# A change to a kernel

A Trainium2 kernel in raw Bass. Each change is traced through the code before it is run; then its result is given, and at the end why.

## The inputs

From the reference program:

~~~python
kernel_name = 'mk_cond_seq_d2_seqx_r8_93f5f1'
~~~

The reference program's inputs, by name, type and shape:

~~~text
x: float32 [32, 128, 128]
cond_2048: float32 [32, 256]
mask_BxS_ik0: int32 [32, 128]
mask_BxSx1_fk1: float32 [32, 128, 1]
L0_cond_norm_scale: float32 [128]
L0_cond_norm_bias: float32 [128]
L0_cond_Wq: float32 [128, 128]
L0_cond_bq: float32 [128]
L0_cond_Wk: float32 [128, 128]
L0_cond_bk: float32 [128]
L0_cond_Wv: float32 [128, 128]
L0_cond_bv: float32 [128]
L0_cond_film_emb_W: float32 [256, 256]
L0_cond_film_emb_b: float32 [256]
L0_cond_film_norm_scale: float32 [128]
L0_cond_film_norm_bias: float32 [128]
L0_cond_film_out_W: float32 [128, 128]
L0_cond_film_out_b: float32 [128]
L1_cond_ln_w: float32 [128]
L1_cond_ln_b: float32 [128]
L1_cond_Wq: float32 [128, 128]
L1_cond_bq: float32 [128]
L1_cond_Wk: float32 [128, 128]
L1_cond_bk: float32 [128]
L1_cond_Wv: float32 [128, 128]
L1_cond_bv: float32 [128]
L1_cond_W_emb: float32 [256, 256]
L1_cond_b_emb: float32 [256]
L1_cond_ln2_w: float32 [128]
L1_cond_ln2_b: float32 [128]
L1_cond_W_out: float32 [128, 128]
L1_cond_b_out: float32 [128]
~~~

## The kernel

This version passes the check below. Parts that the changes do not touch are left out, as marked.

~~~python
from contextlib import ExitStack
import concourse.bass as bass
from concourse import mybir
F32 = mybir.dt.float32
F16 = mybir.dt.float16
BF16 = mybir.dt.bfloat16
I32 = mybir.dt.int32
ALU = mybir.AluOpType
ACT = mybir.ActivationFunctionType
AX = mybir.AxisListType
NSEQ, T, D, E = 32, 128, 128, 256
HEADS = (16, 8)
G = 4
SPL = NSEQ // G
NSTEP = 2 * SPL
EPS = 1e-5
Q, K, V, O = range(4)
NV = 10
V_G1, V_B1, V_BS, V_BT, V_G2, V_B2 = range(4, NV)
def cond_attention(nc, x, cond, mask0, mask1, vectors, weights, emb_w, out):
    ctx = ExitStack()
    with ctx:
        def sb(name, shape, dt=F32):
            return ctx.enter_context(nc.sbuf_tensor(name, shape, dt))
        def two(name, shape, dt=F32):
            return [sb(f"{name}{p}", shape, dt) for p in (0, 1)]
        def sem(name):
            return ctx.enter_context(nc.semaphore(name))
        ident = sb("ident", [128, 128])
# ... lines 30 to 39 left out
        w_lo = sb("w_lo", [128, 2, 3, 128], F16)
        w_emb = sb("w_emb", [128, 2, 2, 256])
        vec_rows = sb("vec_rows", [2 * NV, 128])
        vec_cols = sb("vec_cols", [128, 2 * NV])
        bias_row = sb("bias_row", [1, 2, 512])
        shift_rep = sb("shift_rep", [128, 2, 4])
        bias_hi = sb("bias_hi", [4, 2, 512], F16)
        bias_lo = sb("bias_lo", [4, 2, 512], F16)
        bias_part = sb("bias_part", [4, 2, 512], F16)
        bias2 = sb("bias2", [4, 2, 4, 128], F16)
        k_rows = sb("k_rows", [4, 2, 128], F16)
        ones_34 = sb("ones_34", [4, 1])
        mask_rows = sb("mask_rows", [4, NSTEP * G * T], BF16)
        bq_col = sb("bq_col", [128, 2])
        cond_sb = sb("cond_sb", [NSEQ, E])
        cond_half = sb("cond_half", [NSEQ, E])
        cond_tanh = sb("cond_tanh", [NSEQ, E])
        cond_silu = sb("cond_silu", [NSEQ, E])
        cond_t = sb("cond_t", [128, 2, NSEQ])
# ... lines 59 to 61 left out
        n_valid = sb("n_valid", [NSEQ, 3])
        valid0 = sb("valid0", [NSEQ, T])
        mterm1 = sb("mterm1", [NSEQ, T])
        mparts = sb("mparts", [NSEQ, 3, T], BF16)
        valid = sb("valid", [128, 2 * NSEQ])
        film_1s = sb("film_1s", [128, 2 * NSEQ])
        film_2s = sb("film_2s", [128, 2 * NSEQ])
# ... lines 69 to 72 left out
        x_now = two("x_now", [128, G, 128])
        x_sums = two("x_sums", [128, G, 6])
        x_stat = two("x_stat", [128, G, 2])
        x_adj = two("x_adj", [128, 2, G])
# ... lines 77 to 92 left out
        y_sb = two("y_sb", [128, 512])
        y_sums = two("y_sums", [128, G, 6])
        y_stat = two("y_stat", [128, G, 2])
# ... lines 96 to 101 left out
        bank = [ctx.enter_context(nc.psum_tensor(f"bank{b}", [128, 512], F32)) for b in range(8)]
        b_xt, b_q, b_k, b_v, b_kv, b_y0, b_y1, b_out = bank
        b_y = (b_y0, b_y1)
        x_copied = [sem(f"x_copied{i}") for i in (0, 1)]
        x_in = [sem(f"x_in{i}") for i in range(4)]
        x_now_in = [sem(f"x_now_in{i}") for i in (0, 1)]
        w_in = [sem(f"w_in{l}") for l in (0, 1)]
        vec_in, emb_in, cond_in, mask_in, brow_in, mrow_in = (
            sem(n) for n in ("vec_in", "emb_in", "cond_in", "mask_in", "brow_in", "mrow_in"))
# ... lines 111 to 113 left out
        R = {n: sem("r_" + n) for n in setup.split()}
        RL = {n: [sem(f"r_{n}{l}") for l in (0, 1)]
# ... lines 116 to 118 left out
        S = {n: sem("s_" + n) for n in names.split()}
        AHEAD = {n: 1 for n in "ekt ek kv at y qrsum ynorm ysums ystat yadj".split()}
        AHEAD.update({n: 2 for n in "yrstd z zt u th h out res".split()})
        def wait(eng, name, value):
            if isinstance(value, int) and value <= 0:
                return
            eng.wait_ge(S[name], value + AHEAD.get(name, 0))
        def wait_apart(eng, *pairs):
            on_register = [(name, eng.lower_val(value + AHEAD.get(name, 0))) for name, value in pairs
                           if not isinstance(value, int)]
            for name, value in pairs:
                if isinstance(value, int):
                    wait(eng, name, value)
            if on_register:
                eng.wait_ge(R["ones"], 1)
            for name, value in on_register:
                eng.wait_ge(S[name], value)
        def bodies(eng, body, late_setup=None):
            def single(t):
                body(t, t // 2, t % 2, *[(s // SPL if 0 <= s < NSTEP else None) for s in (t + 1, t, t - 1, t - 2)])
            single(0)
            if late_setup is not None:
                late_setup()
            single(1)
            with eng.Fori(0, SPL // 2 - 1) as pair:
                for j in (0, 1):
                    body(pair * 2 + (2 + j), pair + 1, j, 0, 0, 0, 0)
            for t in (SPL, SPL + 1):
                single(t)
            with eng.Fori(0, SPL // 2 - 2) as pair:
                for j in (0, 1):
                    body(pair * 2 + (SPL + 2 + j), pair + (SPL // 2 + 1), j, 1, 1, 1, 1)
            for t in range(NSTEP - 2, NSTEP + 2):
                single(t)
        def cols(t, n):
            return bass.ds(t * n, n)
        def one(i):
            return slice(i * 128, (i + 1) * 128)
        def flat(ap):
            return ap.rearrange("p b d -> p (b d)")
        def by_seq(ap):
            return ap.rearrange("p (b d) -> p b d", b=G)
        block = ctx.enter_context(nc.Block())
        @block.sync
        def _(sp):
            def load_x(dst, g, n, s):
                sp.dma_start(dst, x[g * G:(g + n) * G].rearrange("b t d -> t b d")).then_inc(s, 16)
            load_x(x_now[0][:, :, :], 0, 1, x_now_in[0])
            sp.dma_start(w_raw[:, 0], weights[:, 0]).then_inc(w_in[0], 16)
            load_x(x_now[1][:, :, :], 1, 1, x_now_in[1])
            for name, n in AHEAD.items():
                sp.sem_inc(S[name], n)
            for i in range(3):
                load_x(xs[:, i * G:(i + 1) * G, :], i, 1, x_in[i])
            sp.dma_start(w_raw[:, 1], weights[:, 1]).then_inc(w_in[1], 16)
            load_x(xs[:, 3 * G:NSEQ, :], 3, SPL - 3, x_in[3])
            def copy(s, p, *written):
                wait_apart(sp, ("xsums", s - 1), ("xnorm", s - 1), *written)
                sp.dma_start(x_now[p][:, :, :], xs[:, cols(s, G), :]).then_inc(x_copied[p], 16)
            for i in (2, 3):
                sp.wait_ge(x_in[i], 16)
                copy(i, i % 2)
            with sp.Fori(0, SPL // 2 - 2) as pair:
                for j in (0, 1):
                    copy(pair * 2 + (4 + j), j)
            with sp.Fori(0, SPL // 2) as pair:
                for j in (0, 1):
                    copy(pair * 2 + (SPL + j), j, ("res", pair * 2 + (1 + j)))
            with sp.Fori(0, SPL // 2) as pair:
                for j in (0, 1):
                    wait_apart(sp, ("res", pair * 2 + (SPL + 1 + j)))
                    sp.dma_start(out[bass.ds((pair * 2 + j) * G, G)].rearrange("b t d -> t b d"),
                                 xs[:, cols(pair * 2 + (SPL + j), G), :]).then_inc(S["dout"], 16)
            sp.wait_ge(S["dout"], 16 * SPL)
        @block.gpsimd
        def _(pool):
            made = [0]
            def step(ins):
                made[0] += 1
                ins.then_inc(R["pool_link"], 1)
                pool.wait_ge(R["pool_link"], made[0])
# ... lines 200 to 204 left out
            nc.gpsimd.tensor_copy(ident16[:], ident[:]).then_inc(R["ident"], 1)
            def shapes(l):
                h, dh = HEADS[l], 128 // HEADS[l]
                step(nc.gpsimd.affine_select(out=head_of[l][:], in_=ones[:, 0:h], pattern=[[-dh, h]], base=0,
                                             channel_multiplier=1, compare_op=ALU.is_ge, fill=0.0))
                step(nc.gpsimd.affine_select(out=head_of[l][:], in_=head_of[l][:], pattern=[[dh, h]], base=dh - 1,
                                             channel_multiplier=-1, compare_op=ALU.is_ge, fill=0.0))
                step(nc.gpsimd.affine_select(out=spread[l][:], in_=ones[0:G * h, :], pattern=[[1, 512]], base=0,
                                             channel_multiplier=-dh, compare_op=ALU.is_ge, fill=0.0))
                step(nc.gpsimd.affine_select(out=spread[l][:], in_=spread[l][:], pattern=[[-1, 512]], base=dh - 1,
                                             channel_multiplier=dh, compare_op=ALU.is_ge, fill=0.0))
                step(nc.gpsimd.tensor_copy(same_head[l][:, :].rearrange("c (h e) -> c h e", h=h),
                                           head_of[l][:, :].unsqueeze(2).broadcast_to([128, h, dh])))
                step(nc.gpsimd.tensor_copy(attn[l][0][:, :, 128:128 + h],
                                           head_of[l][:, :].unsqueeze(1).broadcast_to([128, G, h])))
                nc.gpsimd.tensor_copy(attn[l][1][:, :, 128:128 + h],
                                      head_of[l][:, :].unsqueeze(1).broadcast_to([128, G, h])
                                      ).then_inc(R[f"shapes{l}"], 1)
            def rstd(name, adj, rstd_, s):
                wait(pool, name + "adj", s + 1)
                nc.gpsimd.tensor_tensor(rstd_[:, :], adj[:, 1, :], neg_half[:, :], ALU.pow).then_inc(
                    S[name + "rstd"], 1)
            def norm(name, src, adj, rstd_, dst, s, done, *free):
                wait_apart(pool, (name + "rstd", s + 1), *free)
                for i in range(G):
                    last = nc.gpsimd.tensor_scalar(dst[:, i, :], src[:, i, :], adj[:, 0, i:i + 1], rstd_[:, i:i + 1],
                                                   ALU.add, ALU.mult)
                last.then_inc(S[done], 1)
            rstd("x", x_adj[0], x_rstd[0], 0)
            norm("x", x_now[0], x_adj[0], x_rstd[0], xn[0], 0, "xnorm")
            shapes(0)
            def body(t, m, p, n, a, b, c):
                q = 1 - p
                if c is not None:
                    rstd("y", y_adj[p], y_rstd[p], t - 2)
                    norm("y", by_seq(y_sb[p][:, :]), y_adj[p], y_rstd[p], yn[p], t - 2, "z",
                         ("zt", t - 3 if isinstance(t, int) else t - 2))
                if n is not None:
                    rstd("x", x_adj[q], x_rstd[q], t + 1)
                    norm("x", x_now[q], x_adj[q], x_rstd[q], xn[q], t + 1, "xnorm", ("xt", t))
                if a is not None:
                    wait_apart(pool, ("krsum", t + 1), ("ekt", t - 1))
                    for i in range(G):
                        last = nc.gpsimd.tensor_scalar(ekn_t[p][:, one(i)], ek_t[p][:, one(i)],
                                                       k_rsum[p][:, i:i + 1], 1.0, ALU.mult, ALU.mult)
                    last.then_inc(S["ekn"], 1)
            bodies(pool, body, lambda: shapes(1))
        @block.vector
        def _(dve):
            made = [0]
            def step(ins):
                made[0] += 1
                ins.then_inc(R["dve_link"], 1)
                dve.wait_ge(R["dve_link"], made[0])
            def stats(name, src, sums, stat, s, between=None):
                for i in range(G):
                    last = nc.vector.bn_stats(sums[:, i, :], src(i))
                last.then_inc(S[name + "sums"], 1)
                if between is not None:
                    between()
                wait_apart(dve, (name + "sums", s + 1))
                for i in range(G):
                    last = nc.vector.bn_aggr(stat[:, i, :], sums[:, i, :])
                last.then_inc(S[name + "stat"], 1)
            def vec(l, v):
                return vec_cols[:, l * NV + v:l * NV + v + 1]
            def weights_of(l):
                dve.wait_ge(R["ones"], 1)
                dve.wait_ge(w_in[l], 16)
                nc.vector.tensor_scalar(w_gain[:, l], w_raw[:, l, 0:3], vec(l, V_G1), 1.0, ALU.mult,
                                        ALU.mult).then_inc(RL["w_gain"][l], 1)
                nc.vector.tensor_scalar(shift_rep[:, l, :], ones[:, 0:4], vec(l, V_B1), 1.0, ALU.mult,
                                        ALU.mult).then_inc(RL["shift"][l], 1)
                dve.wait_ge(RL["w_hi"][l], 1)
                nc.vector.tensor_tensor(w_lo[:, l], w_gain[:, l], w_hi[:, l], ALU.subtract).then_inc(RL["w_lo"][l], 1)
            def biases_of(l, ps, ps_bq):
                dve.wait_ge(RL["bias_ps"][l], 1)
                step(nc.vector.tensor_copy(bias_hi[:, l], ps[0:4, :]))
                nc.vector.tensor_tensor(bias_lo[:, l], ps[0:4, :], bias_hi[:, l], ALU.subtract)
                step(nc.vector.tensor_scalar(bias_part[:, l], bias_hi[:, l], ident[0:4, 0:1], 1.0, ALU.mult, ALU.mult))
                step(nc.vector.scalar_tensor_tensor(out=bias2[:, l].rearrange("r n d -> r (n d)"), in0=bias_lo[:, l],
                                                    scalar=ident[0:4, 1:2], in1=bias_part[:, l], op0=ALU.mult,
                                                    op1=ALU.add))
                nc.vector.tensor_scalar(k_rows[:, l], bias2[:, l, K], ones_34[:, 0:1], 1.0, ALU.add, ALU.mult)
                nc.vector.tensor_tensor(bq_col[:, l:l + 1], ps_bq, vec(l, Q), ALU.add).then_inc(RL["biases"][l], 1)
            nc.vector.memset(ones16[:, :], 1.0).then_inc(R["ones16"], 1)
            nc.vector.memset(mask_rows[:, :], 1.0).then_inc(R["mask_ones"], 1)
            dve.wait_ge(R["cols_ps"], 1)
            nc.vector.tensor_copy(vec_cols[:, :], b_xt[:, 0:2 * NV]).then_inc(R["cols"], 1)
            dve.wait_ge(x_now_in[0], 16)
            stats("x", lambda i: x_now[0][:, i, :], x_sums[0], x_stat[0], 0)
            dve.wait_ge(R["cols"], 1)
            weights_of(0)
            dve.wait_ge(mask_in, 32)
            nc.vector.tensor_scalar(mparts[:, 0, :], mask0_i[:, :], 1, -3.0e38, ALU.is_equal, ALU.mult)
            nc.vector.tensor_scalar(mterm1[:, :], mask1_f[:, :], -1.0, 1.0, ALU.mult, ALU.add)
            step(nc.vector.tensor_scalar(valid_raw[:, :], mask0_i[:, :], 1, 1.0, ALU.not_equal, ALU.mult))
            nc.vector.tensor_scalar(mparts[:, 1, :], mterm1[:, :], -999424.0, 1.0, ALU.mult, ALU.mult)
            nc.vector.tensor_scalar(mparts[:, 2, :], mterm1[:, :], -576.0, 1.0, ALU.mult,
                                    ALU.mult).then_inc(R["mask_parts"], 1)
            step(nc.vector.tensor_reduce(n_valid[:, 0:1], valid_raw[:, :], AX.X, ALU.add))
            step(nc.vector.reciprocal(n_valid[:, 1:2], n_valid[:, 0:1]))
            step(nc.vector.tensor_scalar(n_valid[:, 2:3], n_valid[:, 1:2], 0.0, 1.0, ALU.mult, ALU.mult))
            nc.vector.tensor_scalar(valid0[:, :], valid_raw[:, :], n_valid[:, 2:3], None, ALU.add
                                    ).then_inc(R["valid0"], 1)
            dve.wait_ge(R["ident"], 1)
            nc.vector.tensor_tensor(ones_34[:, :], ident[0:4, 2:3], ident[0:4, 3:4], ALU.add)
            biases_of(0, b_q, b_v[:, 0:1])
            dve.wait_ge(R["valid_ps"], 1)
            nc.vector.tensor_copy(valid[:, :], b_kv[:, 0:2 * NSEQ]).then_inc(R["valid_cols"], 1)
            def late_setup():
                weights_of(1)
                dve.wait_ge(cond_in, 16)
                nc.vector.tensor_scalar(cond_half[:, :], cond_sb[:, :], 0.5, 1.0, ALU.mult, ALU.mult
                                        ).then_inc(R["cond_half"], 1)
                biases_of(1, b_kv, b_y1[:, 0:1])
                dve.wait_ge(R["cond_tanh"], 1)
                nc.vector.scalar_tensor_tensor(out=cond_silu[:, :], in0=cond_tanh[:, :], scalar=1.0,
                                               in1=cond_half[:, :], op0=ALU.add, op1=ALU.mult
                                               ).then_inc(R["cond_silu"], 1)
                dve.wait_ge(R["cond_ps"], 1)
                nc.vector.tensor_copy(cond_t[:, :, :], b_out[:, 0:64].rearrange("c (k b) -> c k b", k=2)
                                      ).then_inc(R["cond_cols"], 1)
                dve.wait_ge(R["film_ps"], 1)
                for l in (0, 1):
                    film = slice(l * NSEQ, (l + 1) * NSEQ)
                    sc, sh = b_y0[:, l * 64:l * 64 + 32], b_y0[:, l * 64 + 32:l * 64 + 64]
                    step(nc.vector.tensor_scalar(film_1s[:, film], sc, vec(l, V_BS), 1.0, ALU.add, ALU.add))
                    nc.vector.tensor_scalar(film_a[:, film], film_1s[:, film], vec(l, V_G2), 0.5, ALU.mult, ALU.mult)
                    step(nc.vector.tensor_scalar(film_2s[:, film], film_1s[:, film], vec(l, V_B2), 1.0,
                                                 ALU.mult, ALU.mult))
                    step(nc.vector.scalar_tensor_tensor(out=film_3s[:, film], in0=sh, scalar=vec(l, V_BT),
                                                        in1=film_2s[:, film], op0=ALU.add, op1=ALU.add))
                    last = nc.vector.tensor_scalar(film_b[:, film], film_3s[:, film], 0.5, 1.0, ALU.mult, ALU.mult)
                last.then_inc(R["film"], 1)
            def body(t, m, p, n, a, b, c):
                q = 1 - p
                if n is not None:
                    if isinstance(t, int) and t == 0:
                        dve.wait_ge(x_now_in[1], 16)
                    else:
                        dve.wait_ge(x_copied[q], (m + p) * 16)
                    if not (isinstance(t, int) and t == 0):
                        wait(dve, "xadj", t)
                    stats("x", lambda i: x_now[q][:, i, :], x_sums[q], x_stat[q], t + 1)
                if a is not None:
                    wait(dve, "xh", t + 1)
                    wait(dve, "qc", t - 1)
                    nc.vector.tensor_tensor(xl_t[p][:, :], b_xt[:, :], xh_t[p][:, :], ALU.subtract
                                            ).then_inc(S["xl"], 1)
                if b is not None:
                    wait(dve, "kv", t)
                    wait(dve, "y", t - 2 if isinstance(t, int) else t - 1)
                    nc.vector.tensor_tensor(attn[b][q][:, :, 0:128], by_seq(b_kv[:, :]),
                                            same_head[b][:, :].unsqueeze(1).broadcast_to([128, G, 128]),
                                            ALU.mult).then_inc(S["at"], 1)
                if a is not None:
                    h = HEADS[a]
# ... lines 363 to 369 left out
                    wait(dve, "qmaxt", t + 1)
                    nc.vector.tensor_copy(q_nmax_t[p][0:G * h, :], b_q[0:G * h, 0:64].bitcast(F16)
                                          ).then_inc(S["qmaxT"], 1)
                def k_reciprocal():
                    wait(dve, "kexp", t + 1)
                    wait(dve, "ekn", t - 1)
                    nc.vector.reciprocal(k_rsum[p][:, :], k_sum[p][:, :]).then_inc(S["krsum"], 1)
                if b is not None:
# ... lines 378 to 391 left out
                            q_rsum[q][:, 2 * e:2 * e + 2, 0:hb].unsqueeze(3).broadcast_to([128, 2, hb, 128 // hb]),
                            ALU.mult)
                    last.then_inc(S["ynorm"], 1)
                    wait(dve, "ynorm", t)
                    wait(dve, "yadj", t - 2 if isinstance(t, int) else t - 1)
                    stats("y", lambda i: y_sb[q][:, one(i)], y_sums[q], y_stat[q], t - 1,
                          k_reciprocal if a is not None else None)
                elif a is not None:
                    k_reciprocal()
                if c is not None:
                    wait(dve, "th", t - 1)
                    wait(dve, "out", t - 3 if isinstance(t, int) else t - 2)
                    nc.vector.scalar_tensor_tensor(out=h_t[p][:, :], in0=tanh_t[p][:, :], scalar=1.0,
                                                   in1=u_t[p][:, :], op0=ALU.add, op1=ALU.mult).then_inc(S["h"], 1)
                    wait(dve, "out", t - 1)
                    if isinstance(t, int) and t in (2, 3, 4):
                        dve.wait_ge(x_in[t - 2], 16)
                    nc.vector.tensor_tensor(flat(xs[:, cols(t + (SPL - 2 if c == 0 else -2), G), :]), b_out[:, :],
                                            flat(xs[:, cols(t - 2, G), :]), ALU.add).then_inc(S["res"], 1)
            bodies(dve, body, late_setup)
        @block.scalar
        def _(act):
            act.dma_start(vec_rows[:, :], vectors.rearrange("l v d -> (l v) d")).then_inc(vec_in, 16)
            act.dma_start(mask0_i[:, :], mask0).then_inc(mask_in, 16)
            act.dma_start(mask1_f[:, :], mask1.rearrange("b t one -> b (t one)")).then_inc(mask_in, 16)
            act.dma_start(bias_row[0:1], vectors[:, 0:4, :].rearrange("l v d -> l (v d)").unsqueeze(0)
                          ).then_inc(brow_in, 16)
            act.dma_start(cond_sb[:, :], cond).then_inc(cond_in, 16)
            act.dma_start(w_emb[:, :, :, :], emb_w).then_inc(emb_in, 16)
            def adjust(name, stat, adj, s):
                wait(act, name + "stat", s + 1)
                nc.scalar.activation(adj[:, 1, :], stat[:, :, 1], ACT.Copy, bias=EPS)
                nc.scalar.activation(adj[:, 0, :], stat[:, :, 0], ACT.Copy, scale=-1.0).then_inc(S[name + "adj"], 1)
            def high_parts(l):
                act.wait_ge(RL["w_gain"][l], 1)
                nc.scalar.copy(w_hi[:, l], w_gain[:, l]).then_inc(RL["w_hi"][l], 1)
            adjust("x", x_stat[0], x_adj[0], 0)
            high_parts(0)
            act.wait_ge(R["mask_parts"], 1)
            act.wait_ge(R["mask_ones"], 1)
            n = NSEQ * T
            act.dma_start(mask_rows[2:3, 0:n], mparts[:, 0, :]).then_inc(mrow_in, 16)
            act.dma_start(mask_rows[2:3, n:2 * n], mparts[:, 1, :]).then_inc(mrow_in, 16)
            act.dma_start(mask_rows[3:4, n:2 * n], mparts[:, 2, :]).then_inc(mrow_in, 16)
            act.wait_ge(R["valid_cols"], 1)
            act.wait_ge(RL["biases"][0], 1)
            def late_setup():
                high_parts(1)
                act.wait_ge(R["cond_half"], 1)
                nc.scalar.activation(cond_tanh[:, :], cond_half[:, :], ACT.Tanh).then_inc(R["cond_tanh"], 1)
                act.wait_ge(RL["biases"][1], 1)
                act.wait_ge(R["film"], 1)
            def body(t, m, p, n, a, b, c):
                q = 1 - p
                if b is not None:
                    wait(act, "ekt", t)
                    wait(act, "kv", t - 2 if isinstance(t, int) else t - 1)
                    nc.scalar.copy(ek[q][:, :], b_k[:, :]).then_inc(S["ek"], 1)
                if n is not None:
                    adjust("x", x_stat[q], x_adj[q], t + 1)
                if a is not None:
                    wait(act, "xt", t + 1)
                    wait(act, "qc", t - 1)
                    nc.scalar.copy(xh_t[p][:, :], b_xt[:, :]).then_inc(S["xh"], 1)
                if c is not None:
                    wait(act, "zt", t - 1)
                    wait(act, "h", t - 3 if isinstance(t, int) else t - 2)
                    for i in range(G):
                        col = (t - 2) * G + i
                        last = nc.scalar.activation(u_t[p][:, one(i)], b_out[:, one(i)],
                                                    ACT.Identity, bias=film_b[:, bass.ds(col, 1)],
                                                    scale=film_a[:, bass.ds(col, 1)])
                    last.then_inc(S["u"], 1)
                if a is not None:
                    wait(act, "kmax", t + 1)
                    wait(act, "ekn", t - 1)
                    for i in range(G):
                        last = nc.scalar.activation(ek_t[p][:, one(i)], b_k[:, one(i)],
                                                    ACT.Exp, bias=k_nmax[p][:, i:i + 1],
                                                    accum_out=k_sum[p][:, i:i + 1])
                    last.then_inc(S["kexp"], 1)
                if c is not None:
                    wait(act, "u", t - 1)
                    nc.scalar.activation(tanh_t[p][:, :], u_t[p][:, :], ACT.Tanh).then_inc(S["th"], 1)
                if a is not None:
                    wait(act, "v", t + 1)
                    wait(act, "kv", t - 1)
                    for i in range(G):
                        last = nc.scalar.activation(v_sb[p][:, one(i)], b_v[:, one(i)],
                                                    ACT.Copy, scale=valid[:, bass.ds(t * G + i, 1)])
                    last.then_inc(S["vs"], 1)
                    wait(act, "qc", t + 1)
                    wait(act, "y", t - 1)
                    nc.scalar.activation(eq_t[p][:, :], b_q[:, :], ACT.Exp, bias=bq_col[:, a:a + 1]
                                         ).then_inc(S["eq"], 1)
                if b is not None:
                    adjust("y", y_stat[q], y_adj[q], t - 1)
            bodies(act, body, late_setup)
        @block.tensor
        def _(pe):
            mm = nc.tensor.matmul
            def bias_products(l, ps, ps_bq):
                pe.wait_ge(brow_in, 16)
                pe.wait_ge(w_in[l], 16)
                pe.wait_ge(RL["shift"][l], 1)
                mm(ps[0:4, :], ones[0:1, 0:4], bias_row[0:1, l], start=True, stop=False)
                mm(ps[0:4, 0:384], shift_rep[:, l, :], w_raw[:, l, 0:3].rearrange("c n d -> c (n d)"),
                   start=False, stop=True)
                mm(ps_bq, w_raw[:, l, Q], shift_rep[:, l, 0:1], start=True, stop=True).then_inc(RL["bias_ps"][l], 1)
            pe.wait_ge(R["ident"], 1)
            pe.wait_ge(vec_in, 16)
            nc.tensor.transpose(b_xt[:, 0:2 * NV], vec_rows[:, :], ident[0:2 * NV, 0:2 * NV]).then_inc(R["cols_ps"], 1)
            bias_products(0, b_q, b_v[:, 0:1])
            pe.wait_ge(R["valid0"], 1)
            nc.tensor.transpose(b_kv[:, 0:32], valid0[:, :], ident[0:32, 0:32])
            nc.tensor.transpose(b_kv[:, 32:64], mask1_f[:, :], ident[0:32, 0:32]).then_inc(R["valid_ps"], 1)
            pe.wait_ge(R["cols"], 1)
            pe.wait_ge(RL["biases"][0], 1)
            pe.wait_ge(RL["w_lo"][0], 1)
            pe.wait_ge(R["shapes0"], 1)
            pe.wait_ge(R["ones16"], 1)
            pe.wait_ge(mrow_in, 48)
            def late_setup():
                bias_products(1, b_kv, b_y1[:, 0:1])
                pe.wait_ge(R["cond_silu"], 1)
                for k in (0, 1):
                    last = nc.tensor.transpose(b_out[:, 32 * k:32 + 32 * k], cond_silu[:, 128 * k:128 * k + 128],
                                               ident[0:32, 0:32])
                last.then_inc(R["cond_ps"], 1)
                pe.wait_ge(R["cond_cols"], 1)
                pe.wait_ge(emb_in, 16)
                for l in (0, 1):
                    for part in (0, 1):
                        o = l * 64 + part * 32
                        for k in (0, 1):
                            last = mm(b_y0[:, o:o + 32], w_emb[:, l, k, part * 128:part * 128 + 128], cond_t[:, k, :],
                                      start=(k == 0), stop=(k == 1))
                last.then_inc(R["film_ps"], 1)
                pe.wait_ge(R["film"], 1)
                pe.wait_ge(RL["biases"][1], 1)
                pe.wait_ge(RL["w_lo"][1], 1)
                pe.wait_ge(R["shapes1"], 1)
            def add_bias(ps, l, n, stop=False):
                mm(by_seq(ps[:, :]), ones16[:, :], bias2[0:2, l, n].unsqueeze(1).broadcast_to([2, G, 128]),
                   start=True, stop=stop)
            def body(t, m, p, n, a, b, c):
                q = 1 - p
                if b is not None:
                    wait(pe, "ekn", t)
# ... lines 541 to 572 left out
                if a is not None:
# ... lines 574 to 576 left out
                    mm(b_k[:, :], wl[:, K], xh_t[p][:, :], start=False, stop=False)
                    wait(pe, "xl", t + 1)
                    mm(b_k[:, :], wh[:, K], xl_t[p][:, :], start=False, stop=True).then_inc(S["k"], 1)
                if b is not None:
                    w = 128 + HEADS[b]
                    wait(pe, "at", t)
                    wait(pe, "eq", t)
# ... lines 584 to 589 left out
                if a is not None:
# ... lines 591 to 595 left out
                        mm(b_v[:, one(i)], xh_t[p][:, one(i)], wl[:, V], start=False, stop=False)
                        last = mm(b_v[:, one(i)], xl_t[p][:, one(i)], wh[:, V], start=False, stop=(i == G - 1))
                    last.then_inc(S["v"], 1)
                    wait_apart(pe, ("qmax", t + 1))
                    nc.tensor.transpose(b_q[0:G * h, 0:64].bitcast(F16), q_nmax[p][:, 0:G * h], ident16[:, :]
                                        ).then_inc(S["qmaxt"], 1)
                    wait(pe, "qmaxT", t + 1)
# ... lines 603 to 606 left out
                        last = mm(b_q[:, one(i)], spread[a][:, one(i)], q_nmax_t[p][0:G * h, :], start=False,
                                  stop=(i == G - 1))
                    last.then_inc(S["qc"], 1)
                if c is not None:
                    wait(pe, "u", t - 1)
                    wait(pe, "h", t - 1)
                    add_bias(b_out, c, O)
                    for i in range(G):
                        last = mm(b_out[:, one(i)], h_t[p][:, one(i)], w_raw[:, c, O], start=False, stop=(i == G - 1))
                    last.then_inc(S["out"], 1)
            bodies(pe, body, late_setup)
_VECTORS = [["bq", "bk", "bv", "film_out_b", "norm_scale", "norm_bias", "film_emb_b", "film_norm_scale",
             "film_norm_bias"],
            ["bq", "bk", "bv", "b_out", "ln_w", "ln_b", "b_emb", "ln2_w", "ln2_b"]]
_WEIGHTS = [["Wq", "Wk", "Wv", "film_out_W"], ["Wq", "Wk", "Wv", "W_out"]]
_EMB = ["film_emb_W", "W_emb"]
def kernel(**inputs):
# ... lines 624 to 626 left out
    def of(l, name):
        return _np.asarray(inputs[f"L{l}_cond_{name}"])
# ... lines 629 to 639 left out
    for name, value in given.items():
        a = _np.ascontiguousarray(value)
        arrays[f"in_{name}_dram"] = a
        aps[name] = nc.dram_tensor(f"in_{name}_dram", a.shape, mybir.dt.from_np(a.dtype), kind="ExternalInput").ap()
    out = nc.dram_tensor("out_0_dram", (NSEQ, T, D), F32, kind="ExternalOutput").ap()
# ... lines 645 to 649 left out
~~~

## The check

Each version is built for the chip and then run in the instruction-level simulator with its race detector on. The run must end, and the outputs must be finite and agree with the reference within bounds. A version can fail by a data race, a semaphore race, a deadlock, NaN or inf, wrong values, a read of memory that it has not written, or a refusal by the build. The simulator fills memory that was never written with NaN and refuses most reads of bytes that still belong to an earlier tile.

## Change 1, to the kernel above

~~~diff
--- before.py
+++ after.py
@@ -44,10 +44,10 @@
         bias_row = sb("bias_row", [1, 2, 512])
         shift_rep = sb("shift_rep", [128, 2, 4])
         bias_hi = sb("bias_hi", [4, 2, 512], F16)
-        bias_lo = sb("bias_lo", [4, 2, 512], F16)
         bias_part = sb("bias_part", [4, 2, 512], F16)
         bias2 = sb("bias2", [4, 2, 4, 128], F16)
         k_rows = sb("k_rows", [4, 2, 128], F16)
+        plus_minus = sb("plus_minus", [4, 1])
         ones_34 = sb("ones_34", [4, 1])
         mask_rows = sb("mask_rows", [4, NSTEP * G * T], BF16)
         bq_col = sb("bq_col", [128, 2])
@@ -62,7 +62,8 @@
         n_valid = sb("n_valid", [NSEQ, 3])
         valid0 = sb("valid0", [NSEQ, T])
         mterm1 = sb("mterm1", [NSEQ, T])
-        mparts = sb("mparts", [NSEQ, 3, T], BF16)
+        mparts = sb("mparts", [NSEQ, 4, T], BF16)
+        ones_rows = sb("ones_rows", [2 * NSEQ, 2, T], BF16)
         valid = sb("valid", [128, 2 * NSEQ])
         film_1s = sb("film_1s", [128, 2 * NSEQ])
         film_2s = sb("film_2s", [128, 2 * NSEQ])
@@ -133,12 +134,11 @@
                 eng.wait_ge(R["ones"], 1)
             for name, value in on_register:
                 eng.wait_ge(S[name], value)
-        def bodies(eng, body, late_setup=None):
-            def single(t):
-                body(t, t // 2, t % 2, *[(s // SPL if 0 <= s < NSTEP else None) for s in (t + 1, t, t - 1, t - 2)])
-            single(0)
-            if late_setup is not None:
-                late_setup()
+        def bodies(eng, body, extra):
+            def single(t, extra=None):
+                body(t, t // 2, t % 2, *[(s // SPL if 0 <= s < NSTEP else None) for s in (t + 1, t, t - 1, t - 2)],
+                     extra=extra or (lambda point: None))
+            single(0, extra)
             single(1)
             with eng.Fori(0, SPL // 2 - 1) as pair:
                 for j in (0, 1):
@@ -166,6 +166,9 @@
             load_x(x_now[0][:, :, :], 0, 1, x_now_in[0])
             sp.dma_start(w_raw[:, 0], weights[:, 0]).then_inc(w_in[0], 16)
             load_x(x_now[1][:, :, :], 1, 1, x_now_in[1])
+            sp.wait_ge(R["mask_ones"], 1)
+            for j in (0, 1):
+                sp.dma_start(mask_rows[j:j + 1, :], ones_rows[:, j, :]).then_inc(mrow_in, 16)
             for name, n in AHEAD.items():
                 sp.sem_inc(S[name], n)
             for i in range(3):
@@ -233,7 +236,7 @@
             rstd("x", x_adj[0], x_rstd[0], 0)
             norm("x", x_now[0], x_adj[0], x_rstd[0], xn[0], 0, "xnorm")
             shapes(0)
-            def body(t, m, p, n, a, b, c):
+            def body(t, m, p, n, a, b, c, extra=lambda point: None):
                 q = 1 - p
                 if c is not None:
                     rstd("y", y_adj[p], y_rstd[p], t - 2)
@@ -248,7 +251,8 @@
                         last = nc.gpsimd.tensor_scalar(ekn_t[p][:, one(i)], ek_t[p][:, one(i)],
                                                        k_rsum[p][:, i:i + 1], 1.0, ALU.mult, ALU.mult)
                     last.then_inc(S["ekn"], 1)
-            bodies(pool, body, lambda: shapes(1))
+                extra(0)
+            bodies(pool, body, lambda point: shapes(1))
         @block.vector
         def _(dve):
             made = [0]
@@ -256,12 +260,10 @@
                 made[0] += 1
                 ins.then_inc(R["dve_link"], 1)
                 dve.wait_ge(R["dve_link"], made[0])
-            def stats(name, src, sums, stat, s, between=None):
+            def stats(name, src, sums, stat, s):
                 for i in range(G):
                     last = nc.vector.bn_stats(sums[:, i, :], src(i))
                 last.then_inc(S[name + "sums"], 1)
-                if between is not None:
-                    between()
                 wait_apart(dve, (name + "sums", s + 1))
                 for i in range(G):
                     last = nc.vector.bn_aggr(stat[:, i, :], sums[:, i, :])
@@ -275,32 +277,34 @@
                                         ALU.mult).then_inc(RL["w_gain"][l], 1)
                 nc.vector.tensor_scalar(shift_rep[:, l, :], ones[:, 0:4], vec(l, V_B1), 1.0, ALU.mult,
                                         ALU.mult).then_inc(RL["shift"][l], 1)
+            def low_parts(l):
                 dve.wait_ge(RL["w_hi"][l], 1)
                 nc.vector.tensor_tensor(w_lo[:, l], w_gain[:, l], w_hi[:, l], ALU.subtract).then_inc(RL["w_lo"][l], 1)
             def biases_of(l, ps, ps_bq):
                 dve.wait_ge(RL["bias_ps"][l], 1)
                 step(nc.vector.tensor_copy(bias_hi[:, l], ps[0:4, :]))
-                nc.vector.tensor_tensor(bias_lo[:, l], ps[0:4, :], bias_hi[:, l], ALU.subtract)
-                step(nc.vector.tensor_scalar(bias_part[:, l], bias_hi[:, l], ident[0:4, 0:1], 1.0, ALU.mult, ALU.mult))
-                step(nc.vector.scalar_tensor_tensor(out=bias2[:, l].rearrange("r n d -> r (n d)"), in0=bias_lo[:, l],
+                step(nc.vector.tensor_scalar(bias_part[:, l], bias_hi[:, l], plus_minus[:, 0:1], 1.0, ALU.mult,
+                                             ALU.mult))
+                step(nc.vector.scalar_tensor_tensor(out=bias2[:, l].rearrange("r n d -> r (n d)"), in0=ps[0:4, :],
                                                     scalar=ident[0:4, 1:2], in1=bias_part[:, l], op0=ALU.mult,
                                                     op1=ALU.add))
                 nc.vector.tensor_scalar(k_rows[:, l], bias2[:, l, K], ones_34[:, 0:1], 1.0, ALU.add, ALU.mult)
                 nc.vector.tensor_tensor(bq_col[:, l:l + 1], ps_bq, vec(l, Q), ALU.add).then_inc(RL["biases"][l], 1)
             nc.vector.memset(ones16[:, :], 1.0).then_inc(R["ones16"], 1)
-            nc.vector.memset(mask_rows[:, :], 1.0).then_inc(R["mask_ones"], 1)
+            nc.vector.memset(ones_rows[:, :, :], 1.0).then_inc(R["mask_ones"], 1)
+            nc.vector.memset(mparts[:, 1, :], 0.0)
             dve.wait_ge(R["cols_ps"], 1)
             nc.vector.tensor_copy(vec_cols[:, :], b_xt[:, 0:2 * NV]).then_inc(R["cols"], 1)
+            dve.wait_ge(R["cols"], 1)
+            weights_of(0)
             dve.wait_ge(x_now_in[0], 16)
             stats("x", lambda i: x_now[0][:, i, :], x_sums[0], x_stat[0], 0)
-            dve.wait_ge(R["cols"], 1)
-            weights_of(0)
             dve.wait_ge(mask_in, 32)
             nc.vector.tensor_scalar(mparts[:, 0, :], mask0_i[:, :], 1, -3.0e38, ALU.is_equal, ALU.mult)
             nc.vector.tensor_scalar(mterm1[:, :], mask1_f[:, :], -1.0, 1.0, ALU.mult, ALU.add)
             step(nc.vector.tensor_scalar(valid_raw[:, :], mask0_i[:, :], 1, 1.0, ALU.not_equal, ALU.mult))
-            nc.vector.tensor_scalar(mparts[:, 1, :], mterm1[:, :], -999424.0, 1.0, ALU.mult, ALU.mult)
-            nc.vector.tensor_scalar(mparts[:, 2, :], mterm1[:, :], -576.0, 1.0, ALU.mult,
+            nc.vector.tensor_scalar(mparts[:, 2, :], mterm1[:, :], -999424.0, 1.0, ALU.mult, ALU.mult)
+            nc.vector.tensor_scalar(mparts[:, 3, :], mterm1[:, :], -576.0, 1.0, ALU.mult,
                                     ALU.mult).then_inc(R["mask_parts"], 1)
             step(nc.vector.tensor_reduce(n_valid[:, 0:1], valid_raw[:, :], AX.X, ALU.add))
             step(nc.vector.reciprocal(n_valid[:, 1:2], n_valid[:, 0:1]))
@@ -309,22 +313,32 @@
                                     ).then_inc(R["valid0"], 1)
             dve.wait_ge(R["ident"], 1)
             nc.vector.tensor_tensor(ones_34[:, :], ident[0:4, 2:3], ident[0:4, 3:4], ALU.add)
+            step(nc.vector.tensor_tensor(plus_minus[:, :], ident[0:4, 0:1], ident[0:4, 1:2], ALU.subtract))
             biases_of(0, b_q, b_v[:, 0:1])
+            low_parts(0)
             dve.wait_ge(R["valid_ps"], 1)
             nc.vector.tensor_copy(valid[:, :], b_kv[:, 0:2 * NSEQ]).then_inc(R["valid_cols"], 1)
-            def late_setup():
-                weights_of(1)
-                dve.wait_ge(cond_in, 16)
-                nc.vector.tensor_scalar(cond_half[:, :], cond_sb[:, :], 0.5, 1.0, ALU.mult, ALU.mult
-                                        ).then_inc(R["cond_half"], 1)
-                biases_of(1, b_kv, b_y1[:, 0:1])
-                dve.wait_ge(R["cond_tanh"], 1)
-                nc.vector.scalar_tensor_tensor(out=cond_silu[:, :], in0=cond_tanh[:, :], scalar=1.0,
-                                               in1=cond_half[:, :], op0=ALU.add, op1=ALU.mult
-                                               ).then_inc(R["cond_silu"], 1)
-                dve.wait_ge(R["cond_ps"], 1)
-                nc.vector.tensor_copy(cond_t[:, :, :], b_out[:, 0:64].rearrange("c (k b) -> c k b", k=2)
-                                      ).then_inc(R["cond_cols"], 1)
+            dve.wait_ge(x_now_in[1], 16)
+            stats("x", lambda i: x_now[1][:, i, :], x_sums[1], x_stat[1], 1)
+            def extra_setup(point):
+                if point == 0:
+                    dve.wait_ge(cond_in, 16)
+                    nc.vector.tensor_scalar(cond_half[:, :], cond_sb[:, :], 0.5, 1.0, ALU.mult, ALU.mult
+                                            ).then_inc(R["cond_half"], 1)
+                    weights_of(1)
+                elif point == 1:
+                    dve.wait_ge(R["cond_tanh"], 1)
+                    nc.vector.scalar_tensor_tensor(out=cond_silu[:, :], in0=cond_tanh[:, :], scalar=1.0,
+                                                   in1=cond_half[:, :], op0=ALU.add, op1=ALU.mult
+                                                   ).then_inc(R["cond_silu"], 1)
+                    low_parts(1)
+                    dve.wait_ge(R["cond_ps"], 1)
+                    nc.vector.tensor_copy(cond_t[:, :, :], b_out[:, 0:64].rearrange("c (k b) -> c k b", k=2)
+                                          ).then_inc(R["cond_cols"], 1)
+                else:
+                    biases_of(1, b_kv, b_y1[:, 0:1])
+                    film_columns()
+            def film_columns():
                 dve.wait_ge(R["film_ps"], 1)
                 for l in (0, 1):
                     film = slice(l * NSEQ, (l + 1) * NSEQ)
@@ -337,21 +351,14 @@
                                                         in1=film_2s[:, film], op0=ALU.add, op1=ALU.add))
                     last = nc.vector.tensor_scalar(film_b[:, film], film_3s[:, film], 0.5, 1.0, ALU.mult, ALU.mult)
                 last.then_inc(R["film"], 1)
-            def body(t, m, p, n, a, b, c):
+            def body(t, m, p, n, a, b, c, extra=lambda point: None):
                 q = 1 - p
-                if n is not None:
-                    if isinstance(t, int) and t == 0:
-                        dve.wait_ge(x_now_in[1], 16)
-                    else:
-                        dve.wait_ge(x_copied[q], (m + p) * 16)
-                    if not (isinstance(t, int) and t == 0):
-                        wait(dve, "xadj", t)
-                    stats("x", lambda i: x_now[q][:, i, :], x_sums[q], x_stat[q], t + 1)
                 if a is not None:
                     wait(dve, "xh", t + 1)
                     wait(dve, "qc", t - 1)
                     nc.vector.tensor_tensor(xl_t[p][:, :], b_xt[:, :], xh_t[p][:, :], ALU.subtract
                                             ).then_inc(S["xl"], 1)
+                extra(0)
                 if b is not None:
                     wait(dve, "kv", t)
                     wait(dve, "y", t - 2 if isinstance(t, int) else t - 1)
@@ -370,6 +377,7 @@
                     wait(dve, "qmaxt", t + 1)
                     nc.vector.tensor_copy(q_nmax_t[p][0:G * h, :], b_q[0:G * h, 0:64].bitcast(F16)
                                           ).then_inc(S["qmaxT"], 1)
+                extra(1)
                 def k_reciprocal():
                     wait(dve, "kexp", t + 1)
                     wait(dve, "ekn", t - 1)
@@ -392,10 +400,11 @@
                             q_rsum[q][:, 2 * e:2 * e + 2, 0:hb].unsqueeze(3).broadcast_to([128, 2, hb, 128 // hb]),
                             ALU.mult)
                     last.then_inc(S["ynorm"], 1)
+                    if a is not None:
+                        k_reciprocal()
                     wait(dve, "ynorm", t)
                     wait(dve, "yadj", t - 2 if isinstance(t, int) else t - 1)
-                    stats("y", lambda i: y_sb[q][:, one(i)], y_sums[q], y_stat[q], t - 1,
-                          k_reciprocal if a is not None else None)
+                    stats("y", lambda i: y_sb[q][:, one(i)], y_sums[q], y_stat[q], t - 1)
                 elif a is not None:
                     k_reciprocal()
                 if c is not None:
@@ -403,12 +412,18 @@
                     wait(dve, "out", t - 3 if isinstance(t, int) else t - 2)
                     nc.vector.scalar_tensor_tensor(out=h_t[p][:, :], in0=tanh_t[p][:, :], scalar=1.0,
                                                    in1=u_t[p][:, :], op0=ALU.add, op1=ALU.mult).then_inc(S["h"], 1)
+                if not isinstance(t, int) or t + 2 < NSTEP:
+                    dve.wait_ge(x_copied[p], (m + 1) * 16)
+                    wait(dve, "xadj", t + 1)
+                    stats("x", lambda i: x_now[p][:, i, :], x_sums[p], x_stat[p], t + 2)
+                extra(2)
+                if c is not None:
                     wait(dve, "out", t - 1)
                     if isinstance(t, int) and t in (2, 3, 4):
                         dve.wait_ge(x_in[t - 2], 16)
                     nc.vector.tensor_tensor(flat(xs[:, cols(t + (SPL - 2 if c == 0 else -2), G), :]), b_out[:, :],
                                             flat(xs[:, cols(t - 2, G), :]), ALU.add).then_inc(S["res"], 1)
-            bodies(dve, body, late_setup)
+            bodies(dve, body, extra_setup)
         @block.scalar
         def _(act):
             act.dma_start(vec_rows[:, :], vectors.rearrange("l v d -> (l v) d")).then_inc(vec_in, 16)
@@ -425,34 +440,36 @@
             def high_parts(l):
                 act.wait_ge(RL["w_gain"][l], 1)
                 nc.scalar.copy(w_hi[:, l], w_gain[:, l]).then_inc(RL["w_hi"][l], 1)
+            high_parts(0)
             adjust("x", x_stat[0], x_adj[0], 0)
-            high_parts(0)
             act.wait_ge(R["mask_parts"], 1)
-            act.wait_ge(R["mask_ones"], 1)
-            n = NSEQ * T
-            act.dma_start(mask_rows[2:3, 0:n], mparts[:, 0, :]).then_inc(mrow_in, 16)
-            act.dma_start(mask_rows[2:3, n:2 * n], mparts[:, 1, :]).then_inc(mrow_in, 16)
-            act.dma_start(mask_rows[3:4, n:2 * n], mparts[:, 2, :]).then_inc(mrow_in, 16)
+            for l in (0, 1):
+                for j in (0, 1):
+                    act.dma_start(mask_rows[2 + j:3 + j, l * NSEQ * T:(l + 1) * NSEQ * T], mparts[:, 2 * l + j, :]
+                                  ).then_inc(mrow_in, 16)
             act.wait_ge(R["valid_cols"], 1)
             act.wait_ge(RL["biases"][0], 1)
-            def late_setup():
-                high_parts(1)
-                act.wait_ge(R["cond_half"], 1)
-                nc.scalar.activation(cond_tanh[:, :], cond_half[:, :], ACT.Tanh).then_inc(R["cond_tanh"], 1)
-                act.wait_ge(RL["biases"][1], 1)
-                act.wait_ge(R["film"], 1)
-            def body(t, m, p, n, a, b, c):
+            def extra_setup(point):
+                if point == 0:
+                    act.wait_ge(R["cond_half"], 1)
+                    nc.scalar.activation(cond_tanh[:, :], cond_half[:, :], ACT.Tanh).then_inc(R["cond_tanh"], 1)
+                    high_parts(1)
+                else:
+                    act.wait_ge(RL["biases"][1], 1)
+                    act.wait_ge(R["film"], 1)
+            def body(t, m, p, n, a, b, c, extra=lambda point: None):
                 q = 1 - p
+                if n is not None:
+                    adjust("x", x_stat[q], x_adj[q], t + 1)
                 if b is not None:
                     wait(act, "ekt", t)
                     wait(act, "kv", t - 2 if isinstance(t, int) else t - 1)
                     nc.scalar.copy(ek[q][:, :], b_k[:, :]).then_inc(S["ek"], 1)
-                if n is not None:
-                    adjust("x", x_stat[q], x_adj[q], t + 1)
                 if a is not None:
                     wait(act, "xt", t + 1)
                     wait(act, "qc", t - 1)
                     nc.scalar.copy(xh_t[p][:, :], b_xt[:, :]).then_inc(S["xh"], 1)
+                extra(0)
                 if c is not None:
                     wait(act, "zt", t - 1)
                     wait(act, "h", t - 3 if isinstance(t, int) else t - 2)
@@ -486,7 +503,8 @@
                                          ).then_inc(S["eq"], 1)
                 if b is not None:
                     adjust("y", y_stat[q], y_adj[q], t - 1)
-            bodies(act, body, late_setup)
+                extra(1)
+            bodies(act, body, extra_setup)
         @block.tensor
         def _(pe):
             mm = nc.tensor.matmul
@@ -510,31 +528,33 @@
             pe.wait_ge(RL["w_lo"][0], 1)
             pe.wait_ge(R["shapes0"], 1)
             pe.wait_ge(R["ones16"], 1)
-            pe.wait_ge(mrow_in, 48)
-            def late_setup():
-                bias_products(1, b_kv, b_y1[:, 0:1])
-                pe.wait_ge(R["cond_silu"], 1)
-                for k in (0, 1):
-                    last = nc.tensor.transpose(b_out[:, 32 * k:32 + 32 * k], cond_silu[:, 128 * k:128 * k + 128],
-                                               ident[0:32, 0:32])
-                last.then_inc(R["cond_ps"], 1)
-                pe.wait_ge(R["cond_cols"], 1)
-                pe.wait_ge(emb_in, 16)
-                for l in (0, 1):
-                    for part in (0, 1):
-                        o = l * 64 + part * 32
-                        for k in (0, 1):
-                            last = mm(b_y0[:, o:o + 32], w_emb[:, l, k, part * 128:part * 128 + 128], cond_t[:, k, :],
-                                      start=(k == 0), stop=(k == 1))
-                last.then_inc(R["film_ps"], 1)
-                pe.wait_ge(R["film"], 1)
-                pe.wait_ge(RL["biases"][1], 1)
-                pe.wait_ge(RL["w_lo"][1], 1)
-                pe.wait_ge(R["shapes1"], 1)
+            pe.wait_ge(mrow_in, 96)
+            def extra_setup(point):
+                if point == 0:
+                    bias_products(1, b_kv, b_y1[:, 0:1])
+                else:
+                    pe.wait_ge(R["cond_silu"], 1)
+                    for k in (0, 1):
+                        last = nc.tensor.transpose(b_out[:, 32 * k:32 + 32 * k], cond_silu[:, 128 * k:128 * k + 128],
+                                                   ident[0:32, 0:32])
+                    last.then_inc(R["cond_ps"], 1)
+                    pe.wait_ge(R["cond_cols"], 1)
+                    pe.wait_ge(emb_in, 16)
+                    for l in (0, 1):
+                        for part in (0, 1):
+                            o = l * 64 + part * 32
+                            for k in (0, 1):
+                                last = mm(b_y0[:, o:o + 32], w_emb[:, l, k, part * 128:part * 128 + 128],
+                                          cond_t[:, k, :], start=(k == 0), stop=(k == 1))
+                    last.then_inc(R["film_ps"], 1)
+                    pe.wait_ge(R["film"], 1)
+                    pe.wait_ge(RL["biases"][1], 1)
+                    pe.wait_ge(RL["w_lo"][1], 1)
+                    pe.wait_ge(R["shapes1"], 1)
             def add_bias(ps, l, n, stop=False):
                 mm(by_seq(ps[:, :]), ones16[:, :], bias2[0:2, l, n].unsqueeze(1).broadcast_to([2, G, 128]),
                    start=True, stop=stop)
-            def body(t, m, p, n, a, b, c):
+            def body(t, m, p, n, a, b, c, extra=lambda point: None):
                 q = 1 - p
                 if b is not None:
                     wait(pe, "ekn", t)
@@ -577,6 +597,7 @@
                     mm(b_k[:, :], wl[:, K], xh_t[p][:, :], start=False, stop=False)
                     wait(pe, "xl", t + 1)
                     mm(b_k[:, :], wh[:, K], xl_t[p][:, :], start=False, stop=True).then_inc(S["k"], 1)
+                extra(0)
                 if b is not None:
                     w = 128 + HEADS[b]
                     wait(pe, "at", t)
@@ -607,6 +628,7 @@
                         last = mm(b_q[:, one(i)], spread[a][:, one(i)], q_nmax_t[p][0:G * h, :], start=False,
                                   stop=(i == G - 1))
                     last.then_inc(S["qc"], 1)
+                extra(1)
                 if c is not None:
                     wait(pe, "u", t - 1)
                     wait(pe, "h", t - 1)
@@ -614,7 +636,7 @@
                     for i in range(G):
                         last = mm(b_out[:, one(i)], h_t[p][:, one(i)], w_raw[:, c, O], start=False, stop=(i == G - 1))
                     last.then_inc(S["out"], 1)
-            bodies(pe, body, late_setup)
+            bodies(pe, body, extra_setup)
 _VECTORS = [["bq", "bk", "bv", "film_out_b", "norm_scale", "norm_bias", "film_emb_b", "film_norm_scale",
              "film_norm_bias"],
             ["bq", "bk", "bv", "b_out", "ln_w", "ln_b", "b_emb", "ln2_w", "ln2_b"]]
~~~

### Trace

1. The hunks in order.
 - Buffers: `bias_lo` goes; `plus_minus` [4,1] and `ones_rows` [64,2,128] BF16 arrive; `mparts` grows from 3 to 4 slots.
 - `bodies`: `late_setup` after `single(0)` becomes `extra(point)` called inside body 0.
 - SP: a wait on `mask_ones`, then two DMAs into `mask_rows` rows 0 and 1, each +16 on `mrow_in`.
 - Pool: `shapes(1)` at the end of body 0.
 - DVE: `stats` loses `between`; `low_parts` splits from `weights_of`; `biases_of` drops `bias_lo`; a zero memset of `mparts[:, 1]`; mask1 parts move to slots 2 and 3; stats of sequence 1 before the bodies; in body t, stats of t+2 after `h`; three extra points; `k_reciprocal` before the y stats.
 - ACT: `high_parts(0)` first; four mask DMAs; the x `adjust` moves to the top of the body; two extra points.
 - PE: wait of 96 on `mrow_in`; two extra points, using banks `b_kv`, `b_y1`, `b_out`, `b_y0`.

2. Space. Per partition, `ones_rows` adds 512 bytes, a `mparts` slot 256 and `plus_minus` 4, while `bias_lo` gave back 2·512·2 = 2048. The total falls. No printed line still uses `bias_lo`; lines left out of `body` cannot be checked.

3. Are all bytes of `mask_rows` written, and does the count match? A row has 16·4·128 = 8192 elements. `ones_rows[:, j, :]` is 64·128 = 8192. Rows 2 and 3 get [0:4096] and [4096:8192] from slots 0 and 2, and 1 and 3, each 32·128 = 4096. The old memset is gone, so nothing overlaps these DMAs. Increments are (2+4)·16 = 96, and `pe.wait_ge(mrow_in, 96)` asks for the whole sum, so no partial subset across the two queues can meet it.

4. Who orders the sources? SP waits on `mask_ones`, attached to the `ones_rows` memset. ACT waits on `mask_parts`, attached to the slot 3 write, the last DVE write of `mparts`; the zero memset is far ahead of it, with waiting `step`s between. Dropping ACT's `mask_ones` wait exposes nothing, since that memset no longer touches rows 2 and 3.

5. Value of row 3 in layer 0: it was 1.0, now 0.0. `k_rows` rows 2 and 3 equal 0+1, so the old row added one constant to every key's score, which a softmax cancels. Layer 1 still receives -999424 and -576 through slots 2 and 3. The values hold.

6. Biases. `plus_minus` is (1, -1, 0, 0). `bias_part` is hi·that; `in0=ps[0:4, :]` times `ident[0:4, 1:2]` adds ps in row 1 only. Row 0 is hi, row 1 is ps - hi, rows 2 and 3 are 0: the old result. One tensor input is in PSUM, legal by the Trainium skill's PSUM page, which allows VectorE one such input. Is `plus_minus` complete before use as a pointer scalar? Its `step` waits on `dve_link`, as do `bias_hi`, `bias_part` and `bias2`. The Trainium skill's VectorE page warns that DRAIN alone does not make such reads safe; here the semaphore supplies the order.

7. Stats schedule. Sequences 0 and 1 precede the bodies; body t does t+2 for t = 0..13, reaching 15. `x_copied[p] >= (m+1)*16`: t=0 needs 16 on p=0 (sequence 2), t=7 needs 64 on p=1 (sequence 9, the fourth there), t=13 needs 112 (sequence 15, the seventh). Right each time. The next copy into that buffer, s=4 after t=0, waits `xsums >= 3`, so it follows these reads and cannot supply the counted increment.

8. Can DVE overwrite `x_stat[p]` while ACT reads it? `wait(dve, "xadj", t + 1)` shows sequence t adjusted. Can ACT's earlier `adjust` overwrite `x_adj[q]` while Pool norms sequence t-1? Its `xstat` needs stats of t+1, behind a copy that waited for `xnorm >= t`. Both close, including t=0 where `x_adj[q]` is fresh.

9. Is `xs` safe with stats ahead of `res`? Copy s=8 waits for `res` of sequence 0, produced at t=2, and is consumed at t=6. The residual at t=5 reads sequence 3, loaded under `x_in[3]`; DVE passed `x_copied[1]` at t=1, after SP had waited on `x_in[3]`. Ordered.

10. Deadlock in body 0. ACT's first `adjust` needs stats of sequence 1, issued before DVE's body. ACT writes xh; DVE writes xl, then at extra 0 makes `cond_half`, `w_gain[1]` and `shift[1]`. ACT makes tanh and `w_hi[1]`; PE runs `bias_products(1)`. DVE supplies qmax and `qmaxT` before its extra 1, so PE reaches qc and its extra 1. DVE gives `cond_silu`, PE `cond_ps`, DVE `cond_cols`, PE `film_ps`, and then PE waits for film.

11. DVE meanwhile needs `kexp`: ACT depends only on kmax there and has passed its own extra 0. DVE then needs `x_copied[0]`, which needs `xnorm >= 1`, made by Pool before its body, and `xsums >= 1`. Extra 2 yields `biases[1]` and `film`. `shapes1` follows Pool's `ekn`, which needs `krsum`, already given before extra 2. No cycle appears. SP's new wait depends on an early DVE memset that waits on nothing, so `w_in[1]` and the head-start increments still come.

12. PSUM reuse at the earlier setup point: can PE write `b_kv` while DVE copies `valid` from it? Before extra 0, PE waits on xl; xl needs xh, and ACT waited on `valid_cols` before its body. That chain closes it. `b_y1`, `b_y0` and `b_out` have no user in body 0 since b and c are None. PE leaves extra 1 only after `cond_cols`, `film` and `biases[1]`, so later products cannot meet DVE's reads.

13. Steady state with ACT's `adjust` first: at t it needs stats t+1 from DVE body t-1, whose copy needs the norm of sequence t-1, in Pool body t-2. At t=9 these are all earlier bodies. `k_reciprocal` before the y stats needs `kexp` of t, whose ACT predecessors use y stats of t-2 only. No wait turns forward.

14. Weighing: no fault is found. The riskiest new access is `bias_products(1)` into `b_kv` within body 0, closed by `wait(pe, "xl", t + 1)` behind ACT's `valid_cols` wait. Residual risk lies in the unprinted parts of `body`. A pass is forecast.

Verdict before the run: it passes the check (chance of passing: 88 in 100).

### Result

The version passed the check.

## Why change 1 passed

A near version deadlocked:

~~~text
DeadlockException: Deadlock detected!
simulate(): machine quiescent with 43 timeline(s) still parked — deadlock:
  core 0 I-100: parked on SemWait { wait: SyncWait { sync_type: semaphore, id: 151, ant_name: Some("s_xsums"), wait_mode: sem_ge_reg, wait_value: None, wait_reg: Some("SP_tmp_96") }, receive_overhead_ns: 0 }
  core 0 I-1245: parked on SemWait { wait: SyncWait { sync_type: semaphore, id: 163, ant_name: Some("s_qc"), wait_mode: sem_ge_imm, wait_value: Some(1), wait_reg: None }, receive_overhead_ns: 8 }
[cut]
~~~

From that version to this one:

~~~diff
--- before.py
+++ after.py
@@ -533,5 +533,5 @@
                 if point == 0:
                     bias_products(1, b_kv, b_y1[:, 0:1])
-                elif point == 1:
+                else:
                     pe.wait_ge(R["cond_silu"], 1)
                     for k in (0, 1):
@@ -539,5 +539,4 @@
                                                    ident[0:32, 0:32])
                     last.then_inc(R["cond_ps"], 1)
-                else:
                     pe.wait_ge(R["cond_cols"], 1)
                     pe.wait_ge(emb_in, 16)
@@ -619,5 +618,4 @@
                         last = mm(b_v[:, one(i)], xl_t[p][:, one(i)], wh[:, V], start=False, stop=(i == G - 1))
                     last.then_inc(S["v"], 1)
-                    extra(1)
                     wait_apart(pe, ("qmax", t + 1))
                     nc.tensor.transpose(b_q[0:G * h, 0:64].bitcast(F16), q_nmax[p][:, 0:G * h], ident16[:, :]
@@ -631,5 +629,5 @@
                                   stop=(i == G - 1))
                     last.then_inc(S["qc"], 1)
-                extra(2)
+                extra(1)
                 if c is not None:
                     wait(pe, "u", t - 1)
~~~

The riskiest place was PE's setup in body 0, which waits on `pe.wait_ge(R["cond_silu"], 1)`. DVE makes `cond_silu` at its `extra(1)`, which stands after `wait(dve, "qmaxt", t + 1)` and the `qmaxT` copy. PE therefore must issue the transpose that increments `qmaxt` before it waits for `cond_silu`. In this version PE's `extra(1)` comes after `last.then_inc(S["qc"], 1)`, so the transpose is already issued.

The near version called `extra(1)` just before `wait_apart(pe, ("qmax", t + 1))`, with the `cond_silu` wait in it. PE then waits for DVE's `cond_silu`, while DVE waits for PE's `qmaxt`: a cycle.

The message names its victims, not that pair. `s_qc` with value 1 is likely ACT's `wait(act, "qc", t + 1)` at t = 0, behind the `qc` PE never issues. `s_xsums` on a register is SP's copy loop, starved because DVE never reaches its stats of t+2. The pair itself falls in the cut part or is unprinted.

The deciding rule comes from the code: a wait on one in-order instruction stream must not precede the increment that the awaited engine needs first.

The trace in hindsight. Step 10 decided it: "DVE supplies qmax and qmaxT before its extra 1, so PE reaches qc and its extra 1" is the order the near version broke, and steps 11 and 12 finish the body 0 walk.

Step 4 is false in "with waiting `step`s between": one `step` stands between the zero memset and the `mask_parts` increment, the `valid_raw` one. The waits on `cols` and `xsums` also stand there, so the ordering holds.

The other counts recompute: 8192 elements, 96, and 16, 64 and 112 for `x_copied`. Step 5's use of `k_rows` and step 10's `qmax` lean on left-out lines. The pass settles step 14's doubt about them in the simulator; on a chip it is not run.

To carry over. When setup work is moved into a body shared by several engine streams, check at each insertion point that the wait there does not stand before an increment which the awaited engine needs in order to reach its own part of that setup.
